# A change to a kernel

A Trainium2 kernel in Tile for eight cores. Each change is traced through the code before it is run; then its result is given, and at the end why.

## The inputs

From the reference program:

~~~python
kernel_name = 'mk_macaron_d1_jaxref_r8_1e8380'
~~~

The reference program's inputs, by name, type and shape, before any split over the cores:

~~~text
L0_attn_x: bfloat16 [32, 256, 128]
L0_attn_in_w1: bfloat16 [512, 128]
L0_attn_conv_w1: bfloat16 [256, 1, 4]
L0_attn_conv_b1: bfloat16 [256]
L0_attn_xp_w1: bfloat16 [40, 256]
L0_attn_dtp_w1: bfloat16 [256, 8]
L0_attn_dtp_b1: bfloat16 [256]
L0_attn_A_log1: bfloat16 [256, 16]
L0_attn_Dvec1: bfloat16 [256]
L0_attn_out_w1: bfloat16 [128, 256]
L0_attn_in_w2: bfloat16 [512, 128]
L0_attn_conv_w2: bfloat16 [256, 1, 4]
L0_attn_conv_b2: bfloat16 [256]
L0_attn_xp_w2: bfloat16 [40, 256]
L0_attn_dtp_w2: bfloat16 [256, 8]
L0_attn_dtp_b2: bfloat16 [256]
L0_attn_A_log2: bfloat16 [256, 16]
L0_attn_Dvec2: bfloat16 [256]
L0_attn_out_w2: bfloat16 [128, 256]
L0_ffn_gate_w: bfloat16 [8, 128]
L0_ffn_wg: bfloat16 [8, 512, 128]
L0_ffn_wu: bfloat16 [8, 512, 128]
L0_ffn_wd: bfloat16 [8, 128, 512]
~~~

## The kernel

This version passes the check below.

~~~python
import numpy as np
from concourse import mybir
import concourse.bass as bass
AF = mybir.ActivationFunctionType
ALU = mybir.AluOpType
AX = mybir.AxisListType
BF = mybir.dt.bfloat16
F32 = mybir.dt.float32
NB, L, H = 4, 256, 128
E, I = 8, 512
DI, NS, K = 256, 16, 4
P = 128
def input_shard_spec():
    return {"L0_attn_x": (("core_a", "core_b", "hbm"), None, None)}
def kernel(tc, ins, outs):
    nc = tc.nc
    V, S, G, T = nc.vector, nc.scalar, nc.gpsimd, nc.tensor
    x_in = ins["L0_attn_x"]
    out = outs[0]
    ident_d = nc.inline_tensor(np.eye(P, dtype=np.float32), name="ident_c")
    anti_d = nc.inline_tensor(np.ascontiguousarray(np.eye(P, dtype=np.float32)[::-1]), name="anti_c")
    from contextlib import ExitStack
    es = ExitStack()
    cp = es.enter_context(tc.sbuf_pool(name="const", bufs=1))
    wp = es.enter_context(tc.sbuf_pool(name="work", bufs=2))
    pp = es.enter_context(tc.psum_pool(name="ps", bufs=2))
    dp = es.enter_context(tc.tile_pool(name="dram", bufs=2, space=bass.MemoryType.DRAM))
    ph = {}
    def psum(shape, dt=F32):
        return pp.tile(shape, dt, name="mm", tag="mm")
    identf = cp.tile([P, P], F32, name="identf")
    antif = cp.tile([P, P], F32, name="antif")
    ident = cp.tile([P, P], BF, name="ident")
    anti = cp.tile([P, P], BF, name="anti")
    nc.sync.dma_start(out=identf[:], in_=ident_d[:, :])
    nc.scalar.dma_start(out=antif[:], in_=anti_d[:, :])
    V.tensor_copy(ident[:], identf[:])
    V.tensor_copy(anti[:], antif[:])
    ones1 = cp.tile([P, 1], F32, name="ones1")
    V.memset(ones1[:], 1.0)
    mhalf = cp.tile([P, 4], F32, name="mhalf")
    V.memset(mhalf[:], -0.5)
    sel_d = nc.inline_tensor(np.repeat(np.eye(8, dtype=np.float32)[:, :, None], P, axis=2), name="sel_c")
    sel = cp.tile([8, 8, P], BF, name="sel")
    x_sb = []
    for b in range(NB):
        xb = cp.tile([P, 2, H], BF, name=f"xb{b}")
        xf = cp.tile([P, 2, H], F32, name=f"xf{b}")
        nc.sync.dma_start(out=xb[:], in_=x_in[b].rearrange("(p k) h -> p k h", k=2))
        V.tensor_copy(xf[:], xb[:])
        x_sb.append(xf)
    gate_n = cp.tile([E, H], BF, name="gate_n")
    nc.sync.dma_start(out=gate_n[:], in_=ins["L0_ffn_gate_w"][:, :])
    gateT = cp.tile([H, E], BF, name="gateT")
    tp = psum([P, 1024], BF)
    T.transpose(tp[:, :E], gate_n[:], ident[:E, :E])
    V.tensor_copy(gateT[:], tp[:, :E])
    wgT = cp.tile([H, E, I], BF, name="wgT")
    wuT = cp.tile([H, E, I], BF, name="wuT")
    wdT = cp.tile([P, E, 4, H], BF, name="wdT")
    def load_expert(e):
        wgn = ph['w'].tile([P, 4, H], BF, name="wgn", bufs=3)
        wun = ph['w'].tile([P, 4, H], BF, name="wun", bufs=3)
        wdn = ph['w'].tile([H, I], BF, name="wdn", bufs=3)
        nc.sync.dma_start(out=wgn[:], in_=ins["L0_ffn_wg"][e].rearrange("(p c) h -> p c h", c=4))
        nc.scalar.dma_start(out=wun[:], in_=ins["L0_ffn_wu"][e].rearrange("(p c) h -> p c h", c=4))
        nc.sync.dma_start(out=wdn[:], in_=ins["L0_ffn_wd"][e])
        t1 = psum([P, 1024], BF)
        for c in range(4):
            T.transpose(t1[:, c * P:(c + 1) * P], wgn[:, c], ident[:])
        for c in range(4):
            T.transpose(t1[:, 512 + c * P:512 + (c + 1) * P], wun[:, c], ident[:])
        V.tensor_copy(wgT[:, e], t1[:, :512])
        S.copy(wuT[:, e], t1[:, 512:])
        t2 = psum([P, 1024], BF)
        wv = wdn[:].rearrange("h (p c) -> h c p", c=4)
        for c in range(4):
            T.transpose(t2[:, c * P:(c + 1) * P], wv[:, c], ident[:])
        V.tensor_copy(wdT[:, e], t2[:, :512].rearrange("p (c h) -> p c h", c=4))
    M = []
    def load_mamba(s):
        m = {}
        inw = ph['w'].tile([P, 4, H], BF, name="inw")
        nc.sync.dma_start(out=inw[:], in_=ins["L0_attn_in_w" + s].rearrange("(c p) h -> p c h", p=P))
        small = ph['w'].tile([P, 2, 31], BF, name="small")
        for (nm, lo, w) in (("conv_w", 0, 4), ("conv_b", 4, 1), ("dtp_w", 5, 8), ("dtp_b", 13, 1),
                            ("A_log", 14, 16), ("Dvec", 30, 1)):
            a = ins["L0_attn_" + nm + s]
            src = a.rearrange("(c p) -> p c", p=P).unsqueeze(2) if len(a.shape) == 1 else (
                a.rearrange("(c p) o k -> p c (o k)", p=P) if len(a.shape) == 3 else a.rearrange("(c p) k -> p c k", p=P))
            nc.scalar.dma_start(out=small[:, :, lo:lo + w], in_=src, allow_slow_non_contiguous=True)
        smf = cp.tile([P, 2, 31], F32, name="smf" + s)
        V.tensor_copy(smf[:], small[:])
        m["sm"] = smf
        A = cp.tile([P, 2, NS], F32, name="A" + s)
        S.activation(A[:], smf[:, :, 14:30], AF.Exp)
        V.tensor_scalar(A[:], A[:], -1.0, None, ALU.mult)
        m["A"] = A
        xpn = ph['w'].tile([40, DI], BF, name="xpn")
        nc.sync.dma_start(out=xpn[:], in_=ins["L0_attn_xp_w" + s][:, :])
        ouw = ph['w'].tile([P, DI], BF, name="ouw")
        nc.sync.dma_start(out=ouw[:], in_=ins["L0_attn_out_w" + s][:, :])
        cw = ph['w'].tile([P, 2, 4, H], BF, name="cw")
        for h in range(2):
            for k in range(4):
                V.tensor_scalar(cw[:, h, k], inw[:, h], smf[:, h, k:k + 1], None, ALU.mult)
        xiT = cp.tile([H, 2, 4, P], BF, name="xiT" + s)
        t1 = psum([P, 1024], BF)
        for h in range(2):
            for k in range(4):
                T.transpose(t1[:, (h * 4 + k) * P:(h * 4 + k + 1) * P], cw[:, h, k], ident[:])
        S.copy(xiT[:].rearrange("p a b c -> p (a b c)"), t1[:])
        zT = cp.tile([H, 2, P], BF, name="zT" + s)
        outT = cp.tile([P, 2, H], BF, name="outT" + s)
        xpT = cp.tile([P, 2, 40], BF, name="xpT" + s)
        dtT = ph['w'].tile([8, 2, P], BF, name="dtT")
        t2 = psum([P, 1024], BF)
        for h in range(2):
            T.transpose(t2[:, h * P:(h + 1) * P], inw[:, 2 + h], ident[:])
            T.transpose(t2[:, 256 + h * P:256 + (h + 1) * P], ouw[:, h * P:(h + 1) * P], ident[:])
            T.transpose(t2[:, 512 + h * 40:512 + (h + 1) * 40], xpn[:, h * P:(h + 1) * P], ident[:40, :40])
            T.transpose(t2[:8, 640 + h * P:640 + (h + 1) * P], small[:, h, 5:13], ident[:])
        V.tensor_copy(zT[:].rearrange("p a b -> p (a b)"), t2[:, :256])
        V.tensor_copy(outT[:].rearrange("p a b -> p (a b)"), t2[:, 256:512])
        V.tensor_copy(xpT[:].rearrange("p a b -> p (a b)"), t2[:, 512:592])
        V.tensor_copy(dtT[:].rearrange("p a b -> p (a b)"), t2[:8, 640:896])
        t3 = psum([P, 512])
        for h in range(2):
            T.matmul(t3[:, h * 256:(h + 1) * 256], xpn[:8, h * P:(h + 1) * P], dtT[:].rearrange("p a b -> p (a b)"),
                     start=True, stop=True)
        wdt = cp.tile([P, 2, DI], BF, name="wdt" + s)
        V.tensor_copy(wdt[:].rearrange("p a b -> p (a b)"), t3[:])
        dD = cp.tile([P, 2, P], BF, name="dD" + s)
        for h in range(2):
            V.tensor_scalar(dD[:, h], ident[:], smf[:, h, 30:31], None, ALU.mult)
        m.update(xiT=xiT, zT=zT, outT=outT, xpT=xpT, wdt=wdt, dD=dD)
        M.append(m)
    def layernorm(p):
        st = wp.tile([P, 4, 6], F32, name="st")
        mv = wp.tile([P, 4, 2], F32, name="mv")
        rs = wp.tile([P, 4], F32, name="rs")
        xn = wp.tile([P, 4, H], BF, name="xn", bufs=3)
        for k in range(4):
            V.bn_stats(st[:, k], x_sb[2 * p + k // 2][:, k % 2])
        for k in range(4):
            V.bn_aggr(mv[:, k], st[:, k])
        V.tensor_scalar(rs[:], mv[:, :, 1], 1e-5, None, ALU.add)
        G.tensor_tensor(rs[:], rs[:], mhalf[:], ALU.pow)
        for k in range(4):
            V.tensor_scalar(xn[:, k], x_sb[2 * p + k // 2][:, k % 2], mv[:, k, 0:1], rs[:, k:k + 1],
                            ALU.subtract, ALU.mult)
        return xn
    def route(p, fast):
        xnT = wp.tile([H, 4, P], BF, name="xnT")
        tx = psum([P, 1024], BF)
        xn = layernorm(p)
        for k in range(4):
            T.transpose(tx[:, k * P:(k + 1) * P], xn[:, k], ident[:])
        S.copy(xnT[:].rearrange("p a b -> p (a b)"), tx[:, :512])
        lg_ps = psum([P, 512])
        for k in range(4):
            T.matmul(lg_ps[:, k * 8:(k + 1) * 8], xnT[:, k], gateT[:], start=True, stop=True)
        sh = [P, 4, 8]
        lg = wp.tile(sh, F32, name="lg")
        V.tensor_copy(lg[:].rearrange("p a b -> p (a b)"), lg_ps[:, :32])
        srt = wp.tile(sh, F32, name="srt")
        for k in range(4):
            V.max(srt[:, k], lg[:, k])
        df = wp.tile([P, 4], F32, name="df")
        V.tensor_tensor(df[:], srt[:, :, 0], srt[:, :, 1], ALU.subtract)
        S.activation(df[:], df[:], AF.Tanh, scale=0.5)
        m1 = wp.tile(sh, F32, name="m1")
        V.tensor_tensor(m1[:], lg[:], srt[:, :, 0:1].broadcast_to(sh), ALU.is_ge)
        m2 = wp.tile(sh, F32, name="m2")
        V.tensor_tensor(m2[:], lg[:], srt[:, :, 1:2].broadcast_to(sh), ALU.is_ge)
        w2 = wp.tile([P, 4], F32, name="w2")
        V.tensor_scalar(w2[:], df[:], -0.25, 0.25, ALU.mult, ALU.add)
        V.tensor_scalar(df[:], df[:], 0.5, None, ALU.mult)
        V.tensor_tensor(m1[:], m1[:], df[:].unsqueeze(2).broadcast_to(sh), ALU.mult)
        V.tensor_tensor(m2[:], m2[:], w2[:].unsqueeze(2).broadcast_to(sh), ALU.mult)
        w = wp.tile(sh, BF, name="w")
        V.tensor_tensor(w[:], m1[:], m2[:], ALU.add)
        wt_ps = psum([P, 1024], BF)
        for k in range(4):
            T.transpose(wt_ps[:8, k * P:(k + 1) * P], w[:, k], ident[:])
        wt = wp.tile([8, 512], BF, name="wt")
        V.tensor_copy(wt[:], wt_ps[:8, :512])
        xw = ph['w'].tile([H, 8, 512], BF, name="xw", bufs=2)
        xv = xnT[:].rearrange("p a b -> p (a b)")
        if fast < E:
            wt_d = dp.tile([8, 512], BF, name="wt_d")
            nc.sync.dma_start(out=wt_d[:], in_=wt[:])
            wrep = ph['w'].tile([P, 8, 512], BF, name="wrep", bufs=1)
            nc.sync.dma_start(out=wrep[:, fast:], in_=wt_d[fast:].unsqueeze(0).broadcast_to([P, 8 - fast, 512]))
        for e in range(E):
            if e < fast:
                wr_ps = psum([P, 512])
                T.matmul(wr_ps[:], sel[:, e], wt[:], start=True, stop=True)
                V.tensor_tensor(xw[:, e], wr_ps[:], xv, ALU.mult)
            else:
                G.tensor_tensor(xw[:, e], wrep[:, e], xv, ALU.mult)
        return xv, xw
    def moe(p, mp, rt):
        xv, xw = rt
        acc = mp.tile([P, 4, H], F32, name="acc", bufs=2)
        for e in range(E):
            for ic in range(4):
                g = mp.tile([P, 512], F32, name="g", bufs=2)
                u = mp.tile([P, 512], F32, name="u", bufs=2)
                T.matmul(g[:], wgT[:, e, ic * P:(ic + 1) * P], xv, start=True, stop=True)
                T.matmul(u[:], wuT[:, e, ic * P:(ic + 1) * P], xw[:, e], start=True, stop=True)
                sg = ph['w'].tile([P, 512], BF, name="sg", bufs=3)
                S.activation(sg[:], g[:], AF.Silu)
                hd = ph['w'].tile([P, 512], BF, name="hd", bufs=3)
                V.tensor_tensor(hd[:], sg[:], u[:], ALU.mult)
                for k in range(4):
                    T.matmul(acc[:, k], hd[:, k * P:(k + 1) * P], wdT[:, e, ic],
                             start=(e == 0 and ic == 0 and k == 0), stop=(e == E - 1 and ic == 3),
                             skip_group_check=True)
                yield
        for i in range(2):
            xb = x_sb[2 * p + i]
            V.tensor_tensor(xb[:], xb[:], acc[:, 2 * i:2 * i + 2], ALU.add)
        yield
    D = []
    for r in range(2):
        D.append(dict(
            xc=cp.tile([P, 2, 2, 512], BF, name=f"xc{r}"), sz=cp.tile([P, 2, 2, 512], BF, name=f"sz{r}"),
            dl=cp.tile([P, 2, 2, 512], F32, name=f"dl{r}"), ds=cp.tile([P, 2, 512], F32, name=f"ds{r}"),
            du=cp.tile([P, 2, 2, 512], BF, name=f"du{r}"), cbu=cp.tile([P, 2, 512], BF, name=f"cbu{r}"),
            bc=dp.tile([32, 2, 512], BF, name=f"bc{r}", bufs=1)))
    ones16 = cp.tile([16, P], BF, name="ones16")
    V.memset(ones16[:], 1.0)
    xns = {}
    def pre(p, r):
        c0 = p * 256
        if r == 0:
            xns[p] = layernorm(p)
            yield
        if True:
            m, d = M[r], D[r]
            sm = m["sm"]
            tx = psum([P, 2, 2, P])
            for i in range(2):
                for k in range(2):
                    T.matmul(tx[:, k, i], xns[p][:, 2 * i + (k if r == 0 else 1 - k)], ident[:] if r == 0 else anti[:],
                             start=True, stop=True)
            xT = wp.tile([H, 2, 2, 2 + P], BF, name="xT")
            G.memset(xT[:, :, :, 0:2], 0.0)
            S.copy(xT[:, :, :, 2:], tx[:])
            yield
            for h in range(2):
                xc_ps = psum([P, 2, 2, P])
                for q in range(2):
                    for tap in range(4):
                        o = q - 3 + tap
                        T.matmul(xc_ps[:, q], m["xiT"][:, h, tap], xT[:, o % 2, :, 2 + o // 2:2 + o // 2 + P],
                                 start=(tap == 0), stop=(tap == 3))
                S.activation(d["xc"][:, h, :, c0:c0 + 256], xc_ps[:].rearrange("p a b c -> p a (b c)"), AF.Silu,
                             bias=sm[:, h, 4:5])
                z_ps = psum([P, 2, 2, P])
                for q in range(2):
                    T.matmul(z_ps[:, q], m["zT"][:, h], xT[:, q, :, 2:], start=True, stop=True)
                S.activation(d["sz"][:, h, :, c0:c0 + 256], z_ps[:].rearrange("p a b c -> p a (b c)"), AF.Silu)
                yield
            xs = [d["xc"][:, kk, :, c0:c0 + 256] for kk in range(2)]
            bc_ps = psum([P, 2, 256])
            for kk in range(2):
                T.matmul(bc_ps[:32], m["xpT"][:, kk, 8:40], xs[kk], start=(kk == 0), stop=(kk == 1))
            bc = wp.tile([32, 2, 256], BF, name="bc")
            S.copy(bc[:], bc_ps[:32])
            nc.sync.dma_start(out=d["bc"][:, :, c0:c0 + 256], in_=bc[:])
            c_ps = psum([P, 512])
            for kk in range(2):
                T.matmul(c_ps[:16, :256], m["xpT"][:, kk, 24:40], d["xc"][:, kk, 0, c0:c0 + 256],
                         start=(kk == 0), stop=(kk == 1))
            cb = wp.tile([16, 256], BF, name="cb")
            V.tensor_tensor(cb[:], bc[:16, 0], c_ps[:16, :256], ALU.mult)
            yield
            cb_ps = psum([P, 512])
            T.matmul(cb_ps[:, :256], ones16[:], cb[:], start=True, stop=True)
            cbr = wp.tile([P, 256], BF, name="cbr", bufs=4)
            S.copy(cbr[:], cb_ps[:, :256])
            d[f"cbr{p}"] = cbr
            yield
    def gates(p, r):
        c0 = p * 256
        m, d = M[r], D[r]
        sm = m["sm"]
        for h in range(2):
            dl_ps = psum([P, 2, 256])
            for kk in range(2):
                T.matmul(dl_ps[:], m["wdt"][:, kk, h * P:(h + 1) * P], d["xc"][:, kk, :, c0:c0 + 256],
                         start=(kk == 0), stop=(kk == 1))
            lo = wp.tile([P, 2, 256], F32, name="lo")
            V.tensor_scalar(lo[:], dl_ps[:], sm[:, h, 13:14], 30.0, ALU.add, ALU.min)
            S.activation(lo[:], lo[:], AF.Exp)
            S.activation(lo[:], lo[:], AF.Ln, bias=ones1[:])
            dl = d["dl"][:, h, :, c0:c0 + 256]
            V.scalar_tensor_tensor(dl, dl_ps[:], sm[:, h, 13:14], lo[:], ALU.add, ALU.max)
            V.tensor_tensor(d["du"][:, h, :, c0:c0 + 256], dl, d["xc"][:, h, :, c0:c0 + 256], ALU.mult)
            G.tensor_tensor(d["ds"][:, h, c0:c0 + 256], d["dl"][:, h, 0, c0:c0 + 256], d["dl"][:, h, 1, c0:c0 + 256],
                            ALU.add)
            G.tensor_tensor(d["cbu"][:, h, c0:c0 + 256], d["du"][:, h, 0, c0:c0 + 256], d[f"cbr{p}"][:], ALU.mult)
            yield
    def core(r, sp):
        m, d = M[r], D[r]
        A = m["A"]
        ygs = []
        for h in range(2):
            y_ps = sp.tile([P, 2, 512], F32, name="y", bufs=1)
            T.matmul(y_ps[:, 0], m["dD"][:, h], d["xc"][:, h, 0], start=True, stop=False)
            T.matmul(y_ps[:, 1], m["dD"][:, h], d["xc"][:, h, 1], start=True, stop=False)
            for q in range(8):
                n0 = 2 * q
                br = ph['w'].tile([P, 2, 2, 512], BF, name="br", bufs=2)
                cr = ph['w'].tile([P, 2, 2, 512], BF, name="cr", bufs=3)
                nc.sync.dma_start(out=br[:], in_=d["bc"][n0:n0 + 2].unsqueeze(0).broadcast_to([P, 2, 2, 512]))
                nc.sync.dma_start(out=cr[:, :, 1], in_=d["bc"][16 + n0:18 + n0, 1].unsqueeze(0).broadcast_to([P, 2, 512]))
                nc.sync.dma_start(out=cr[:, :, 0, 0:511],
                                  in_=d["bc"][16 + n0:18 + n0, 0, 1:512].unsqueeze(0).broadcast_to([P, 2, 511]))
                pd = ph['w'].tile([P, 2, 512], F32, name="pd", bufs=3)
                ao = ph['w'].tile([P, 2, 512], BF, name="ao", bufs=3)
                ae = ph['w'].tile([P, 2, 512], BF, name="ae", bufs=3)
                for n in range(2):
                    sc = A[:, h, n0 + n:n0 + n + 1]
                    S.activation(ao[:, n], d["dl"][:, h, 1], AF.Exp, scale=sc)
                    S.activation(pd[:, n], d["ds"][:, h], AF.Exp, scale=sc)
                    S.activation(ae[:, n, 0:511], d["dl"][:, h, 0, 1:512], AF.Exp, scale=sc)
                G.memset(pd[:].rearrange("p n (b j) -> p n b j", b=NB)[:, :, :, 0:1], 0.0)
                G.memset(ae[:].rearrange("p n (b j) -> p n b j", b=NB)[:, :, :, 127:128], 0.0)
                z = ph['w'].tile([P, 2, 2, 512], BF, name="z", bufs=3)
                V.tensor_tensor(z[:], br[:], d["du"][:, h].unsqueeze(1).broadcast_to([P, 2, 2, 512]), ALU.mult)
                v = ph['w'].tile([P, 2, 512], BF, name="v", bufs=3)
                V.tensor_tensor(v[:], ao[:], z[:, :, 0], ALU.mult)
                db = sp.tile([P, 2, 512], F32, name="db", bufs=2)
                for n in range(2):
                    T.matmul(db[:, n], ident[:], z[:, n, 1], start=True, stop=False)
                    T.matmul(db[:, n], ident[:], v[:, n], start=False, stop=True)
                hs = ph['w'].tile([P, 2, 512], BF, name="hs", bufs=3)
                V.tensor_tensor_scan(hs[:].rearrange("p a b -> p (a b)"), pd[:].rearrange("p a b -> p (a b)"),
                                     db[:].rearrange("p a b -> p (a b)"), 0.0, ALU.mult, ALU.add)
                to = ph['w'].tile([P, 2, 512], BF, name="to", bufs=3)
                t1 = ph['w'].tile([P, 2, 512], BF, name="t1", bufs=3)
                te = ph['w'].tile([P, 2, 512], BF, name="te", bufs=3)
                G.tensor_tensor(to[:], hs[:], cr[:, :, 1], ALU.mult)
                V.tensor_tensor(t1[:], hs[:], ae[:], ALU.mult)
                G.tensor_tensor(te[:, :, 0:511], t1[:, :, 0:511], cr[:, :, 0, 0:511], ALU.mult)
                for n in range(2):
                    last = q == 7 and n == 1
                    T.matmul(y_ps[:, 1], ident[:], to[:, n], start=False, stop=last)
                    T.matmul(y_ps[:, 0, 1:512], ident[:], te[:, n, 0:511], start=False, stop=False, skip_group_check=True)
                yield
            T.matmul(y_ps[:, 0], ident[:], d["cbu"][:, h], start=False, stop=True)
            yg = ph['w'].tile([P, 2, 512], BF, name="yg", bufs=2)
            V.tensor_tensor(yg[:], y_ps[:], d["sz"][:, h], ALU.mult)
            ygs.append(yg)
        for p in range(2):
            o_ps = psum([P, 4, H])
            for i in range(2):
                for k in range(2):
                    for h in range(2):
                        c = (2 * p + i) * P
                        T.matmul(o_ps[:, 2 * i + k], ygs[h][:, k, c:c + P], m["outT"][:, h], start=(h == 0), stop=(h == 1))
            for i in range(2):
                xb = x_sb[2 * p + i]
                V.tensor_tensor(xb[:], xb[:], o_ps[:, 2 * i:2 * i + 2], ALU.add)
    def finish(b):
        mine = cp.tile([P, 2 * H], BF, name=f"mine{b}")
        V.tensor_copy(mine[:], x_sb[b][:].rearrange("p a b -> p (a b)"))
        every = ph['w'].tile([P, 8, 2 * H], BF, name="every", bufs=1)
        with tc.collective(replica_groups=[list(range(8))], shared_outs=[every[:]], sems=1) as cc:
            (recv,) = cc.sems
            cc.remote_dma_broadcast_einops(every[:], mine[:], remote_sem=recv, repeat="R p f -> S p R f")
            cc.wait_inc(recv, 16, acquire=[every[:]])
        ov = out.rearrange("(r b) (p k) h -> b p r (k h)", b=NB, k=2)
        nc.sync.dma_start(out=ov[b], in_=every[:])
    def drain(*gens):
        live = list(gens)
        while live:
            for g in list(live):
                try:
                    next(g)
                except StopIteration:
                    live.remove(g)
    from itertools import chain
    with tc.psum_pool(name="moe1", bufs=2) as mp, tc.sbuf_pool(name="moe1s", bufs=2) as ph["w"]:
        sel_f = ph["w"].tile([8, 8, P], F32, name="sel_f", bufs=1)
        nc.scalar.dma_start(out=sel_f[:], in_=sel_d[:, :, :])
        G.tensor_copy(sel[:], sel_f[:])
        load_expert(0)
        rt = [route(0, 3)]
        m0 = moe(0, mp, rt[0])
        for e in range(1, E):
            load_expert(e)
            for _ in range(4):
                next(m0)
        rt.append(route(1, 0))
        drain(m0)
        load_mamba("1")
        load_mamba("2")
        drain(moe(1, mp, rt[1]), pre(0, 0))
    drain(pre(1, 0))
    with tc.psum_pool(name="ssm", bufs=1, reuse_waits="tile") as sp, tc.sbuf_pool(name="ssms", bufs=2, reuse_waits="tile") as ph["w"]:
        drain(gates(0, 0), gates(1, 0))
        c0 = core(0, sp)
        next(c0)
        next(c0)
        drain(chain(pre(0, 1), pre(1, 1), gates(0, 1), gates(1, 1)), c0)
        drain(core(1, sp))
    with tc.psum_pool(name="moe2", bufs=2, reuse_waits="tile") as mp, tc.sbuf_pool(name="moe2s", bufs=2, reuse_waits="tile") as ph["w"]:
        for p in range(2):
            drain(moe(p, mp, route(p, 3 - 3 * p)))
            for i in range(2):
                finish(2 * p + i)
    es.close()
~~~

## The check

Each version is built for the chip and then run in the instruction-level simulator with its race detector on. The run must end, and the outputs must be finite and agree with the reference within bounds. A version can fail by a data race, a semaphore race, a deadlock, NaN or inf, wrong values, a read of memory that it has not written, or a refusal by the build. The simulator fills memory that was never written with NaN and refuses most reads of bytes that still belong to an earlier tile. Tile gives a tile its slot at its first write; tiles of one tag take their slots in the order in which the code first writes them, while other ready work may be reordered; a deadlock over slots is found when the kernel is built. The race detector takes semaphore waits and drains, with what follows from them, as order. Queue order serves between TensorE's matmuls and transposes, except in the row-tile case below; on another engine it does not order a compute instruction's write after an earlier compute instruction's read, whatever the distance. It also counts as data races, when nothing orders them, two engines on one PSUM bank and 32-partition quadrant, reads included; two matmuls from different row tiles of one tiling mode into one bank and quadrant; and two Pool instructions in which different Q7 cores both read or both write the same 16 partitions, the cores being counted from each operand's start partition. A wait on an engine's compute instruction covers its earlier compute instructions. Most reads of SBUF or PSUM bytes last written under another tensor's name are refused, padding included.

## Change 1, to the kernel above

~~~diff
--- before.py
+++ after.py
@@ -23,8 +23,11 @@
     es = ExitStack()
     cp = es.enter_context(tc.sbuf_pool(name="const", bufs=1))
     wp = es.enter_context(tc.sbuf_pool(name="work", bufs=2))
+    rp = es.enter_context(tc.sbuf_pool(name="route", bufs=2))
     pp = es.enter_context(tc.psum_pool(name="ps", bufs=2))
     dp = es.enter_context(tc.tile_pool(name="dram", bufs=2, space=bass.MemoryType.DRAM))
+    from itertools import chain
+    from contextlib import nullcontext
     ph = {}
     def psum(shape, dt=F32):
         return pp.tile(shape, dt, name="mm", tag="mm")
@@ -135,71 +138,98 @@
             V.tensor_scalar(dD[:, h], ident[:], smf[:, h, 30:31], None, ALU.mult)
         m.update(xiT=xiT, zT=zT, outT=outT, xpT=xpT, wdt=wdt, dD=dD)
         M.append(m)
-    def layernorm(p):
+    def layernorm(p, box):
         st = wp.tile([P, 4, 6], F32, name="st")
         mv = wp.tile([P, 4, 2], F32, name="mv")
         rs = wp.tile([P, 4], F32, name="rs")
         xn = wp.tile([P, 4, H], BF, name="xn", bufs=3)
+        box.append(xn)
         for k in range(4):
             V.bn_stats(st[:, k], x_sb[2 * p + k // 2][:, k % 2])
         for k in range(4):
             V.bn_aggr(mv[:, k], st[:, k])
         V.tensor_scalar(rs[:], mv[:, :, 1], 1e-5, None, ALU.add)
         G.tensor_tensor(rs[:], rs[:], mhalf[:], ALU.pow)
+        yield
         for k in range(4):
             V.tensor_scalar(xn[:, k], x_sb[2 * p + k // 2][:, k % 2], mv[:, k, 0:1], rs[:, k:k + 1],
                             ALU.subtract, ALU.mult)
-        return xn
-    def route(p, fast):
-        xnT = wp.tile([H, 4, P], BF, name="xnT")
+    def route(p, fast, res):
+        xnT = rp.tile([H, 4, P], BF, name="xnT")
+        xn_box = []
+        yield from layernorm(p, xn_box)
+        xn = xn_box[0]
+        yield
         tx = psum([P, 1024], BF)
-        xn = layernorm(p)
         for k in range(4):
             T.transpose(tx[:, k * P:(k + 1) * P], xn[:, k], ident[:])
+        yield
         S.copy(xnT[:].rearrange("p a b -> p (a b)"), tx[:, :512])
+        yield
         lg_ps = psum([P, 512])
         for k in range(4):
             T.matmul(lg_ps[:, k * 8:(k + 1) * 8], xnT[:, k], gateT[:], start=True, stop=True)
+        yield
         sh = [P, 4, 8]
         lg = wp.tile(sh, F32, name="lg")
         V.tensor_copy(lg[:].rearrange("p a b -> p (a b)"), lg_ps[:, :32])
         srt = wp.tile(sh, F32, name="srt")
         for k in range(4):
             V.max(srt[:, k], lg[:, k])
-        df = wp.tile([P, 4], F32, name="df")
-        V.tensor_tensor(df[:], srt[:, :, 0], srt[:, :, 1], ALU.subtract)
-        S.activation(df[:], df[:], AF.Tanh, scale=0.5)
         m1 = wp.tile(sh, F32, name="m1")
-        V.tensor_tensor(m1[:], lg[:], srt[:, :, 0:1].broadcast_to(sh), ALU.is_ge)
         m2 = wp.tile(sh, F32, name="m2")
-        V.tensor_tensor(m2[:], lg[:], srt[:, :, 1:2].broadcast_to(sh), ALU.is_ge)
-        w2 = wp.tile([P, 4], F32, name="w2")
-        V.tensor_scalar(w2[:], df[:], -0.25, 0.25, ALU.mult, ALU.add)
-        V.tensor_scalar(df[:], df[:], 0.5, None, ALU.mult)
-        V.tensor_tensor(m1[:], m1[:], df[:].unsqueeze(2).broadcast_to(sh), ALU.mult)
-        V.tensor_tensor(m2[:], m2[:], w2[:].unsqueeze(2).broadcast_to(sh), ALU.mult)
         w = wp.tile(sh, BF, name="w")
-        V.tensor_tensor(w[:], m1[:], m2[:], ALU.add)
+        if fast:
+            df = wp.tile([P, 4], F32, name="df")
+            V.tensor_tensor(df[:], srt[:, :, 0], srt[:, :, 1], ALU.subtract)
+            S.activation(df[:], df[:], AF.Tanh, scale=0.5)
+            V.tensor_tensor(m1[:], lg[:], srt[:, :, 0:1].broadcast_to(sh), ALU.is_ge)
+            V.tensor_tensor(m2[:], lg[:], srt[:, :, 1:2].broadcast_to(sh), ALU.is_ge)
+            yield
+            w2 = wp.tile([P, 4], F32, name="w2")
+            V.tensor_scalar(w2[:], df[:], -0.25, 0.25, ALU.mult, ALU.add)
+            V.tensor_scalar(df[:], df[:], 0.5, None, ALU.mult)
+            V.tensor_tensor(m1[:], m1[:], df[:].unsqueeze(2).broadcast_to(sh), ALU.mult)
+            V.tensor_tensor(m2[:], m2[:], w2[:].unsqueeze(2).broadcast_to(sh), ALU.mult)
+            V.tensor_tensor(w[:], m1[:], m2[:], ALU.add)
+        else:
+            V.tensor_tensor(m1[:], lg[:], srt[:, :, 0:1].broadcast_to(sh), ALU.subtract)
+            S.activation(m1[:], m1[:], AF.Exp)
+            V.tensor_tensor(m2[:], lg[:], srt[:, :, 1:2].broadcast_to(sh), ALU.is_ge)
+            yield
+            V.tensor_tensor(m1[:], m1[:], m2[:], ALU.mult)
+            sm_ = wp.tile([P, 4], F32, name="sm_")
+            V.tensor_reduce(sm_[:], m1[:], AX.X, ALU.add)
+            V.tensor_scalar(sm_[:], sm_[:], 2.0, None, ALU.mult)
+            V.reciprocal(sm_[:], sm_[:])
+            V.tensor_tensor(w[:], m1[:], sm_[:].unsqueeze(2).broadcast_to(sh), ALU.mult)
+        yield
         wt_ps = psum([P, 1024], BF)
         for k in range(4):
             T.transpose(wt_ps[:8, k * P:(k + 1) * P], w[:, k], ident[:])
+        yield
         wt = wp.tile([8, 512], BF, name="wt")
         V.tensor_copy(wt[:], wt_ps[:8, :512])
-        xw = ph['w'].tile([H, 8, 512], BF, name="xw", bufs=2)
+        xw = rp.tile([H, 8, 512], BF, name="xw")
         xv = xnT[:].rearrange("p a b -> p (a b)")
+        res.append((xv, xw))
         if fast < E:
             wt_d = dp.tile([8, 512], BF, name="wt_d")
             nc.sync.dma_start(out=wt_d[:], in_=wt[:])
-            wrep = ph['w'].tile([P, 8, 512], BF, name="wrep", bufs=1)
+            wrep = rp.tile([P, 8, 512], BF, name="wrep", bufs=1)
             nc.sync.dma_start(out=wrep[:, fast:], in_=wt_d[fast:].unsqueeze(0).broadcast_to([P, 8 - fast, 512]))
+        yield
+        yield
         for e in range(E):
             if e < fast:
                 wr_ps = psum([P, 512])
                 T.matmul(wr_ps[:], sel[:, e], wt[:], start=True, stop=True)
                 V.tensor_tensor(xw[:, e], wr_ps[:], xv, ALU.mult)
-            else:
+            elif fast:
                 G.tensor_tensor(xw[:, e], wrep[:, e], xv, ALU.mult)
-        return xv, xw
+            elif e % 4 == 0:
+                V.tensor_tensor(xw[:, e:e + 4], wrep[:, e:e + 4], xv.unsqueeze(1).broadcast_to([P, 4, 512]), ALU.mult)
+                yield
     def moe(p, mp, rt):
         xv, xw = rt
         acc = mp.tile([P, 4, H], F32, name="acc", bufs=2)
@@ -210,7 +240,7 @@
                 T.matmul(g[:], wgT[:, e, ic * P:(ic + 1) * P], xv, start=True, stop=True)
                 T.matmul(u[:], wuT[:, e, ic * P:(ic + 1) * P], xw[:, e], start=True, stop=True)
                 sg = ph['w'].tile([P, 512], BF, name="sg", bufs=3)
-                S.activation(sg[:], g[:], AF.Silu)
+                ph['silu'] = S.activation(sg[:], g[:], AF.Silu)
                 hd = ph['w'].tile([P, 512], BF, name="hd", bufs=3)
                 V.tensor_tensor(hd[:], sg[:], u[:], ALU.mult)
                 for k in range(4):
@@ -222,149 +252,263 @@
             xb = x_sb[2 * p + i]
             V.tensor_tensor(xb[:], xb[:], acc[:, 2 * i:2 * i + 2], ALU.add)
         yield
-    D = []
-    for r in range(2):
-        D.append(dict(
-            xc=cp.tile([P, 2, 2, 512], BF, name=f"xc{r}"), sz=cp.tile([P, 2, 2, 512], BF, name=f"sz{r}"),
-            dl=cp.tile([P, 2, 2, 512], F32, name=f"dl{r}"), ds=cp.tile([P, 2, 512], F32, name=f"ds{r}"),
-            du=cp.tile([P, 2, 2, 512], BF, name=f"du{r}"), cbu=cp.tile([P, 2, 512], BF, name=f"cbu{r}"),
-            bc=dp.tile([32, 2, 512], BF, name=f"bc{r}", bufs=1)))
+    D = {}
+    for p in range(2):
+        for r in range(2):
+            D[p, r] = dict(
+                xc=cp.tile([P, 2, 2, 256], BF, name=f"xc{p}{r}"), sz=cp.tile([P, 2, 2, 256], BF, name=f"sz{p}{r}"),
+                cbr=cp.tile([P, 256], BF, name=f"cbr{p}{r}"),
+                bc=dp.tile([32, 2, 256], BF, name=f"bc{p}{r}", bufs=1))
     ones16 = cp.tile([16, P], BF, name="ones16")
     V.memset(ones16[:], 1.0)
     xns = {}
+    def pre_tx(p, r):
+        tx = psum([P, 2, 2, P])
+        for i in range(2):
+            for k in range(2):
+                T.matmul(tx[:, k, i], xns[p][0][:, 2 * i + (k if r == 0 else 1 - k)], ident[:] if r == 0 else anti[:],
+                         start=True, stop=True)
+        return tx
+    def pre_xt(p, r, tx):
+        xT = wp.tile([H, 2, 2, 2 + P], BF, name="xT")
+        G.memset(xT[:, :, :, 0:2], 0.0)
+        S.copy(xT[:, :, :, 2:], tx[:])
+        D[p, r]["xT"] = xT
+    def pre_xc(p, r, h, ps):
+        m, xT = M[r], D[p, r]["xT"]
+        xc_ps = ps([P, 2, 2, P])
+        for q in range(2):
+            for tap in range(4):
+                o = q - 3 + tap
+                T.matmul(xc_ps[:, 1 - q], m["xiT"][:, h, tap], xT[:, o % 2, :, 2 + o // 2:2 + o // 2 + P],
+                         start=(tap == 0), stop=(tap == 3))
+        return lambda: S.activation(D[p, r]["xc"][:, h], xc_ps[:].rearrange("p a b c -> p a (b c)"), AF.Silu,
+                                    bias=m["sm"][:, h, 4:5])
+    def pre_z(p, r, h, ps):
+        m, xT = M[r], D[p, r]["xT"]
+        z_ps = ps([P, 2, 2, P])
+        for q in range(2):
+            T.matmul(z_ps[:, 1 - q], m["zT"][:, h], xT[:, q, :, 2:], start=True, stop=True)
+        return lambda: S.activation(D[p, r]["sz"][:, h], z_ps[:].rearrange("p a b c -> p a (b c)"), AF.Silu)
+    def pre_bc(p, r):
+        m, d = M[r], D[p, r]
+        bc_ps = psum([P, 2, 256])
+        for kk in range(2):
+            T.matmul(bc_ps[:32], m["xpT"][:, kk, 8:40], d["xc"][:, kk], start=(kk == 0), stop=(kk == 1))
+        c_ps = psum([P, 512])
+        for kk in range(2):
+            T.matmul(c_ps[:16, :256], m["xpT"][:, kk, 24:40], d["xc"][:, kk, 1], start=(kk == 0), stop=(kk == 1))
+        yield
+        bc = wp.tile([32, 2, 256], BF, name="bc")
+        S.copy(bc[:], bc_ps[:32])
+        nc.sync.dma_start(out=d["bc"][:], in_=bc[:])
+        cb = wp.tile([16, 256], BF, name="cb")
+        V.tensor_tensor(cb[:], bc[:16, 1], c_ps[:16, :256], ALU.mult)
+        yield
+        cb_ps = psum([P, 512])
+        T.matmul(cb_ps[:, :256], ones16[:], cb[:], start=True, stop=True)
+        yield
+        S.copy(d["cbr"][:], cb_ps[:, :256])
     def pre(p, r):
-        c0 = p * 256
         if r == 0:
-            xns[p] = layernorm(p)
+            xns[p] = []
+            yield from layernorm(p, xns[p])
+        pre_xt(p, r, pre_tx(p, r))
+        yield
+        for h in range(2):
+            pre_xc(p, r, h, psum)()
+            pre_z(p, r, h, psum)()
             yield
-        if True:
-            m, d = M[r], D[r]
-            sm = m["sm"]
-            tx = psum([P, 2, 2, P])
-            for i in range(2):
-                for k in range(2):
-                    T.matmul(tx[:, k, i], xns[p][:, 2 * i + (k if r == 0 else 1 - k)], ident[:] if r == 0 else anti[:],
-                             start=True, stop=True)
-            xT = wp.tile([H, 2, 2, 2 + P], BF, name="xT")
-            G.memset(xT[:, :, :, 0:2], 0.0)
-            S.copy(xT[:, :, :, 2:], tx[:])
-            yield
-            for h in range(2):
-                xc_ps = psum([P, 2, 2, P])
-                for q in range(2):
-                    for tap in range(4):
-                        o = q - 3 + tap
-                        T.matmul(xc_ps[:, q], m["xiT"][:, h, tap], xT[:, o % 2, :, 2 + o // 2:2 + o // 2 + P],
-                                 start=(tap == 0), stop=(tap == 3))
-                S.activation(d["xc"][:, h, :, c0:c0 + 256], xc_ps[:].rearrange("p a b c -> p a (b c)"), AF.Silu,
-                             bias=sm[:, h, 4:5])
-                z_ps = psum([P, 2, 2, P])
-                for q in range(2):
-                    T.matmul(z_ps[:, q], m["zT"][:, h], xT[:, q, :, 2:], start=True, stop=True)
-                S.activation(d["sz"][:, h, :, c0:c0 + 256], z_ps[:].rearrange("p a b c -> p a (b c)"), AF.Silu)
-                yield
-            xs = [d["xc"][:, kk, :, c0:c0 + 256] for kk in range(2)]
-            bc_ps = psum([P, 2, 256])
-            for kk in range(2):
-                T.matmul(bc_ps[:32], m["xpT"][:, kk, 8:40], xs[kk], start=(kk == 0), stop=(kk == 1))
-            bc = wp.tile([32, 2, 256], BF, name="bc")
-            S.copy(bc[:], bc_ps[:32])
-            nc.sync.dma_start(out=d["bc"][:, :, c0:c0 + 256], in_=bc[:])
-            c_ps = psum([P, 512])
-            for kk in range(2):
-                T.matmul(c_ps[:16, :256], m["xpT"][:, kk, 24:40], d["xc"][:, kk, 0, c0:c0 + 256],
-                         start=(kk == 0), stop=(kk == 1))
-            cb = wp.tile([16, 256], BF, name="cb")
-            V.tensor_tensor(cb[:], bc[:16, 0], c_ps[:16, :256], ALU.mult)
-            yield
-            cb_ps = psum([P, 512])
-            T.matmul(cb_ps[:, :256], ones16[:], cb[:], start=True, stop=True)
-            cbr = wp.tile([P, 256], BF, name="cbr", bufs=4)
-            S.copy(cbr[:], cb_ps[:, :256])
-            d[f"cbr{p}"] = cbr
-            yield
+        yield from pre_bc(p, r)
     def gates(p, r):
-        c0 = p * 256
-        m, d = M[r], D[r]
+        m, d = M[r], D[p, r]
         sm = m["sm"]
+        d["dl"] = dlt = wp.tile([P, 1028], F32, name="dl")
+        d["ds"] = ds = wp.tile([P, 2, 256], F32, name="ds")
+        d["du"] = du = wp.tile([P, 2, 2, 256], BF, name="du")
+        d["cbu"] = cbu = wp.tile([P, 2, 256], BF, name="cbu")
+        G.memset(dlt[:, 1024:1028], 0.0)
+        dps = []
         for h in range(2):
             dl_ps = psum([P, 2, 256])
             for kk in range(2):
-                T.matmul(dl_ps[:], m["wdt"][:, kk, h * P:(h + 1) * P], d["xc"][:, kk, :, c0:c0 + 256],
-                         start=(kk == 0), stop=(kk == 1))
+                T.matmul(dl_ps[:], m["wdt"][:, kk, h * P:(h + 1) * P], d["xc"][:, kk], start=(kk == 0), stop=(kk == 1))
+            dps.append(dl_ps)
+        yield
+        los = []
+        for h in range(2):
             lo = wp.tile([P, 2, 256], F32, name="lo")
-            V.tensor_scalar(lo[:], dl_ps[:], sm[:, h, 13:14], 30.0, ALU.add, ALU.min)
-            S.activation(lo[:], lo[:], AF.Exp)
-            S.activation(lo[:], lo[:], AF.Ln, bias=ones1[:])
-            dl = d["dl"][:, h, :, c0:c0 + 256]
-            V.scalar_tensor_tensor(dl, dl_ps[:], sm[:, h, 13:14], lo[:], ALU.add, ALU.max)
-            V.tensor_tensor(d["du"][:, h, :, c0:c0 + 256], dl, d["xc"][:, h, :, c0:c0 + 256], ALU.mult)
-            G.tensor_tensor(d["ds"][:, h, c0:c0 + 256], d["dl"][:, h, 0, c0:c0 + 256], d["dl"][:, h, 1, c0:c0 + 256],
-                            ALU.add)
-            G.tensor_tensor(d["cbu"][:, h, c0:c0 + 256], d["du"][:, h, 0, c0:c0 + 256], d[f"cbr{p}"][:], ALU.mult)
-            yield
-    def core(r, sp):
-        m, d = M[r], D[r]
-        A = m["A"]
-        ygs = []
-        for h in range(2):
-            y_ps = sp.tile([P, 2, 512], F32, name="y", bufs=1)
-            T.matmul(y_ps[:, 0], m["dD"][:, h], d["xc"][:, h, 0], start=True, stop=False)
-            T.matmul(y_ps[:, 1], m["dD"][:, h], d["xc"][:, h, 1], start=True, stop=False)
-            for q in range(8):
-                n0 = 2 * q
-                br = ph['w'].tile([P, 2, 2, 512], BF, name="br", bufs=2)
-                cr = ph['w'].tile([P, 2, 2, 512], BF, name="cr", bufs=3)
-                nc.sync.dma_start(out=br[:], in_=d["bc"][n0:n0 + 2].unsqueeze(0).broadcast_to([P, 2, 2, 512]))
-                nc.sync.dma_start(out=cr[:, :, 1], in_=d["bc"][16 + n0:18 + n0, 1].unsqueeze(0).broadcast_to([P, 2, 512]))
-                nc.sync.dma_start(out=cr[:, :, 0, 0:511],
-                                  in_=d["bc"][16 + n0:18 + n0, 0, 1:512].unsqueeze(0).broadcast_to([P, 2, 511]))
-                pd = ph['w'].tile([P, 2, 512], F32, name="pd", bufs=3)
-                ao = ph['w'].tile([P, 2, 512], BF, name="ao", bufs=3)
-                ae = ph['w'].tile([P, 2, 512], BF, name="ae", bufs=3)
-                for n in range(2):
-                    sc = A[:, h, n0 + n:n0 + n + 1]
-                    S.activation(ao[:, n], d["dl"][:, h, 1], AF.Exp, scale=sc)
-                    S.activation(pd[:, n], d["ds"][:, h], AF.Exp, scale=sc)
-                    S.activation(ae[:, n, 0:511], d["dl"][:, h, 0, 1:512], AF.Exp, scale=sc)
-                G.memset(pd[:].rearrange("p n (b j) -> p n b j", b=NB)[:, :, :, 0:1], 0.0)
-                G.memset(ae[:].rearrange("p n (b j) -> p n b j", b=NB)[:, :, :, 127:128], 0.0)
-                z = ph['w'].tile([P, 2, 2, 512], BF, name="z", bufs=3)
-                V.tensor_tensor(z[:], br[:], d["du"][:, h].unsqueeze(1).broadcast_to([P, 2, 2, 512]), ALU.mult)
-                v = ph['w'].tile([P, 2, 512], BF, name="v", bufs=3)
-                V.tensor_tensor(v[:], ao[:], z[:, :, 0], ALU.mult)
-                db = sp.tile([P, 2, 512], F32, name="db", bufs=2)
-                for n in range(2):
-                    T.matmul(db[:, n], ident[:], z[:, n, 1], start=True, stop=False)
-                    T.matmul(db[:, n], ident[:], v[:, n], start=False, stop=True)
-                hs = ph['w'].tile([P, 2, 512], BF, name="hs", bufs=3)
-                V.tensor_tensor_scan(hs[:].rearrange("p a b -> p (a b)"), pd[:].rearrange("p a b -> p (a b)"),
-                                     db[:].rearrange("p a b -> p (a b)"), 0.0, ALU.mult, ALU.add)
-                to = ph['w'].tile([P, 2, 512], BF, name="to", bufs=3)
-                t1 = ph['w'].tile([P, 2, 512], BF, name="t1", bufs=3)
-                te = ph['w'].tile([P, 2, 512], BF, name="te", bufs=3)
-                G.tensor_tensor(to[:], hs[:], cr[:, :, 1], ALU.mult)
-                V.tensor_tensor(t1[:], hs[:], ae[:], ALU.mult)
-                G.tensor_tensor(te[:, :, 0:511], t1[:, :, 0:511], cr[:, :, 0, 0:511], ALU.mult)
-                for n in range(2):
-                    last = q == 7 and n == 1
-                    T.matmul(y_ps[:, 1], ident[:], to[:, n], start=False, stop=last)
-                    T.matmul(y_ps[:, 0, 1:512], ident[:], te[:, n, 0:511], start=False, stop=False, skip_group_check=True)
-                yield
-            T.matmul(y_ps[:, 0], ident[:], d["cbu"][:, h], start=False, stop=True)
-            yg = ph['w'].tile([P, 2, 512], BF, name="yg", bufs=2)
-            V.tensor_tensor(yg[:], y_ps[:], d["sz"][:, h], ALU.mult)
-            ygs.append(yg)
-        for p in range(2):
-            o_ps = psum([P, 4, H])
-            for i in range(2):
-                for k in range(2):
-                    for h in range(2):
-                        c = (2 * p + i) * P
-                        T.matmul(o_ps[:, 2 * i + k], ygs[h][:, k, c:c + P], m["outT"][:, h], start=(h == 0), stop=(h == 1))
-            for i in range(2):
-                xb = x_sb[2 * p + i]
-                V.tensor_tensor(xb[:], xb[:], o_ps[:, 2 * i:2 * i + 2], ALU.add)
+            V.tensor_scalar(lo[:], dps[h][:], sm[:, h, 13:14], 30.0, ALU.add, ALU.min)
+            los.append(lo)
+        with tc.issue_after(ph["silu"].ins) if (p, r) == (0, 0) else nullcontext():
+            for h in range(2):
+                S.activation(los[h][:], los[h][:], AF.Exp)
+            for h in range(2):
+                S.activation(los[h][:], los[h][:], AF.Ln, bias=ones1[:])
+        yield
+        for h in range(2):
+            dl = dlt[:, h * 512:(h + 1) * 512].rearrange("p (s j) -> p s j", s=2)
+            V.scalar_tensor_tensor(dl, dps[h][:], sm[:, h, 13:14], los[h][:], ALU.add, ALU.max)
+            V.tensor_tensor(du[:, h], dl, d["xc"][:, h], ALU.mult)
+            G.tensor_tensor(ds[:, h], dl[:, 0], dl[:, 1], ALU.add)
+            G.tensor_tensor(cbu[:, h], du[:, h, 1], d["cbr"][:], ALU.mult)
+    def fetch_b(p, r, h, q):
+        n0 = 4 * q
+        d = D[p, r]
+        br = ph['w'].tile([P, 4, 2, 256], BF, name="br", bufs=2)
+        nc.sync.dma_start(out=br[:], in_=d["bc"][n0:n0 + 4].unsqueeze(0).broadcast_to([P, 4, 2, 256]))
+        return dict(p=p, r=r, h=h, q=q, d=d, br=br)
+    def fetch_c(t):
+        n0, d = 4 * t["q"], t["d"]
+        t["cr"] = cr = ph['w'].tile([P, 4, 2, 256], BF, name="cr", bufs=3)
+        nc.sync.dma_start(out=cr[:, :, 0], in_=d["bc"][16 + n0:20 + n0, 0].unsqueeze(0).broadcast_to([P, 4, 256]))
+        nc.sync.dma_start(out=cr[:, :, 1, 0:255],
+                          in_=d["bc"][16 + n0:20 + n0, 1, 1:256].unsqueeze(0).broadcast_to([P, 4, 255]))
+    def exps(t):
+        h, n0, d = t["h"], 4 * t["q"], t["d"]
+        A = M[t["r"]]["A"]
+        t["aa"] = aa = ph['w'].tile([P, 4, 2, 256], BF, name="aa", bufs=4)
+        t["pd"] = pd = ph['w'].tile([P, 4, 256], F32, name="pd", bufs=3)
+        dl = d["dl"][:, h * 512:h * 512 + 514].rearrange("p (s j) -> p s j", s=2)[:, :, 0:256]
+        for n in range(4):
+            S.activation(aa[:, n], dl, AF.Exp, scale=A[:, h, n0 + n:n0 + n + 1])
+        for n in range(4):
+            S.activation(pd[:, n], d["ds"][:, h], AF.Exp, scale=A[:, h, n0 + n:n0 + n + 1])
+    def cut(t):
+        G.memset(t["pd"][:].rearrange("p n (b j) -> p n b j", b=2)[:, :, :, 0:1], 0.0)
+        G.memset(t["aa"][:].rearrange("p n s (b j) -> p n s b j", b=2)[:, :, 1, :, 127:128], 0.0)
+    def weigh_z(t):
+        t["z"] = z = ph['w'].tile([P, 4, 2, 256], BF, name="z", bufs=2)
+        du = t["d"]["du"][:, t["h"]].rearrange("p s j -> p (s j)")
+        V.tensor_tensor(z[:].rearrange("p n s j -> p n (s j)"), t["br"][:].rearrange("p n s j -> p n (s j)"),
+                        du.unsqueeze(1).broadcast_to([P, 4, 512]), ALU.mult)
+    def weigh_v(t):
+        t["v"] = v = ph['w'].tile([P, 4, 256], BF, name="v", bufs=2)
+        V.tensor_tensor(v[:], t["aa"][:, :, 0], t["z"][:, :, 1], ALU.mult)
+    def pairsum(t, sp):
+        t["db"] = db = sp.tile([P, 4, 256], F32, name="db", bufs=2)
+        for n in range(0, 4, 2):
+            T.matmul(db[:, n:n + 2], ident[:], t["z"][:, n:n + 2, 0], start=True, stop=False)
+        for n in range(0, 4, 2):
+            T.matmul(db[:, n:n + 2], ident[:], t["v"][:, n:n + 2], start=False, stop=True)
+    def scan(t):
+        t["hs"] = hs = ph['w'].tile([P, 4, 256], BF, name="hs", bufs=2)
+        V.tensor_tensor_scan(hs[:].rearrange("p a b -> p (a b)"), t["pd"][:].rearrange("p a b -> p (a b)"),
+                             t["db"][:].rearrange("p a b -> p (a b)"), 0.0, ALU.mult, ALU.add)
+        t["to"] = to = ph['w'].tile([P, 4, 256], BF, name="to", bufs=2)
+        G.tensor_tensor(to[:], hs[:], t["cr"][:, :, 0], ALU.mult)
+    def carry(t):
+        t["t1"] = t1 = ph['w'].tile([P, 4, 256], BF, name="t1", bufs=2)
+        t["te"] = te = ph['w'].tile([P, 4, 256], BF, name="te", bufs=2)
+        V.tensor_tensor(t1[:], t["hs"][:], t["aa"][:, :, 1], ALU.mult)
+        G.tensor_tensor(te[:, :, 0:255], t1[:, :, 0:255], t["cr"][:, :, 1, 0:255], ALU.mult)
+    cur = {}
+    def emit_y(t, sp):
+        r, h, q, d = t["r"], t["h"], t["q"], t["d"]
+        if q == 0:
+            cur["y"] = sp.tile([P, 2, 256], F32, name="y", bufs=1)
+            T.matmul(cur["y"][:], M[r]["dD"][:, h], d["xc"][:, h], start=True, stop=False, skip_group_check=True)
+        y_ps = cur["y"]
+        for n in range(4):
+            T.matmul(y_ps[:, 0], ident[:], t["to"][:, n], start=False, stop=q == 3 and n == 3, skip_group_check=True)
+        for n in range(4):
+            T.matmul(y_ps[:, 1, 1:256], ident[:], t["te"][:, n, 0:255], start=False, stop=False, skip_group_check=True)
+        if q == 3:
+            T.matmul(y_ps[:, 1], ident[:], d["cbu"][:, h], start=False, stop=True, skip_group_check=True)
+    def gate_y(t):
+        yg = ph['w'].tile([P, 2, 256], BF, name="yg", bufs=4)
+        V.tensor_tensor(yg[:], cur["y"][:], t["d"]["sz"][:, t["h"]], ALU.mult)
+        t["d"]["yg", t["h"]] = yg
+    def out_proj(p, r):
+        o_ps = psum([P, 4, H])
+        for i in range(2):
+            for k in range(2):
+                for h in range(2):
+                    T.matmul(o_ps[:, 2 * i + k], D[p, r]["yg", h][:, 1 - k, i * P:(i + 1) * P], M[r]["outT"][:, h],
+                             start=(h == 0), stop=(h == 1))
+        yield
+        for i in range(2):
+            xb = x_sb[2 * p + i]
+            V.tensor_tensor(xb[:], xb[:], o_ps[:, 2 * i:2 * i + 2], ALU.add)
+    def pre_late(p, sp):
+        def ps3(shape, dt=F32):
+            return sp.tile(shape, dt, name="sd", bufs=1)
+        txs = [pre_tx(p, r) for r in range(2)]
+        yield
+        for r in range(2):
+            pre_xt(p, r, txs[r])
+        yield
+        a = [pre_xc(p, 0, 0, psum), pre_xc(p, 0, 1, psum), pre_xc(p, 1, 0, ps3)]
+        yield
+        a[0]()
+        f = pre_xc(p, 1, 1, psum)
+        a[1]()
+        g = pre_z(p, 0, 0, psum)
+        a[2]()
+        a = pre_z(p, 0, 1, ps3)
+        f()
+        f = pre_z(p, 1, 0, psum)
+        g()
+        g = pre_z(p, 1, 1, psum)
+        a()
+        f()
+        g()
+        yield
+        yield from pre_bc(p, 0)
+        yield from gates(p, 0)
+        yield from pre_bc(p, 1)
+        yield from gates(p, 1)
+    def core(sp, rt):
+        U = [(p, r, h, q) for p in range(2) for r in range(2) for h in range(2) for q in range(4)]
+        N = len(U)
+        u = {}
+        side = chain(gates(0, 1), pre_late(1, sp))
+        tail = []
+        for i in range(3):
+            u[i] = fetch_b(*U[i])
+            if i < 2:
+                fetch_c(u[i])
+            exps(u[i])
+            if i < 2:
+                weigh_z(u[i])
+                weigh_v(u[i])
+                pairsum(u[i], sp)
+        cut(u[0])
+        for i in range(N + 1):
+            if i + 3 < N:
+                u[i + 3] = fetch_b(*U[i + 3])
+                exps(u[i + 3])
+            if i + 2 < N:
+                fetch_c(u[i + 2])
+            if i < N:
+                scan(u[i])
+                if i + 1 < N:
+                    cut(u[i + 1])
+            if i + 2 < N:
+                weigh_z(u[i + 2])
+            if i < N:
+                carry(u[i])
+            if i + 2 < N:
+                weigh_v(u[i + 2])
+            if i >= 1:
+                t = u[i - 1]
+                emit_y(t, sp)
+                if i + 2 < N:
+                    pairsum(u[i + 2], sp)
+                if t["q"] == 3:
+                    gate_y(t)
+                    if t["h"] == 1:
+                        tail.append(out_proj(t["p"], t["r"]))
+                        if (t["p"], t["r"]) == (0, 1):
+                            tail.append(route(0, 0, rt))
+            elif i + 2 < N:
+                pairsum(u[i + 2], sp)
+            next(side, None)
+            while tail and next(tail[0], 0) == 0:
+                tail.pop(0)
+        for g in tail:
+            for _ in g:
+                pass
     def finish(b):
         mine = cp.tile([P, 2 * H], BF, name=f"mine{b}")
         V.tensor_copy(mine[:], x_sb[b][:].rearrange("p a b -> p (a b)"))
@@ -383,34 +527,42 @@
                     next(g)
                 except StopIteration:
                     live.remove(g)
-    from itertools import chain
+    def run(g):
+        for _ in g:
+            pass
+    EN = mybir.EngineType
     with tc.psum_pool(name="moe1", bufs=2) as mp, tc.sbuf_pool(name="moe1s", bufs=2) as ph["w"]:
         sel_f = ph["w"].tile([8, 8, P], F32, name="sel_f", bufs=1)
         nc.scalar.dma_start(out=sel_f[:], in_=sel_d[:, :, :])
         G.tensor_copy(sel[:], sel_f[:])
         load_expert(0)
-        rt = [route(0, 3)]
+        rt = []
+        run(route(0, 3, rt))
         m0 = moe(0, mp, rt[0])
         for e in range(1, E):
             load_expert(e)
             for _ in range(4):
                 next(m0)
-        rt.append(route(1, 0))
+            if e == 3:
+                run(route(1, 1, rt))
         drain(m0)
         load_mamba("1")
         load_mamba("2")
-        drain(moe(1, mp, rt[1]), pre(0, 0))
-    drain(pre(1, 0))
+        drain(moe(1, mp, rt[1]), chain(pre(0, 0), pre(0, 1)))
+    xns[1] = []
+    run(layernorm(1, xns[1]))
+    rt = []
     with tc.psum_pool(name="ssm", bufs=1, reuse_waits="tile") as sp, tc.sbuf_pool(name="ssms", bufs=2, reuse_waits="tile") as ph["w"]:
-        drain(gates(0, 0), gates(1, 0))
-        c0 = core(0, sp)
-        next(c0)
-        next(c0)
-        drain(chain(pre(0, 1), pre(1, 1), gates(0, 1), gates(1, 1)), c0)
-        drain(core(1, sp))
+        run(gates(0, 0))
+        with tc.manual_schedule(engines={EN.PE, EN.Activation, EN.DVE, EN.Pool}):
+            core(sp, rt)
     with tc.psum_pool(name="moe2", bufs=2, reuse_waits="tile") as mp, tc.sbuf_pool(name="moe2s", bufs=2, reuse_waits="tile") as ph["w"]:
-        for p in range(2):
-            drain(moe(p, mp, route(p, 3 - 3 * p)))
-            for i in range(2):
-                finish(2 * p + i)
+        r1 = route(1, 3, rt)
+        m0 = moe(0, mp, rt[0])
+        drain(m0, r1)
+        finish(0)
+        finish(1)
+        drain(moe(1, mp, rt[1]))
+        finish(2)
+        finish(3)
     es.close()
~~~

### Trace

1. Hunks in order.
- New pool `rp` with tags xnT, xw (2 slots) and wrep (1 slot); `chain` and `nullcontext` are imported early.
- `layernorm` and `route` become generators. `route` returns through `res`, gains a softmax branch for `fast == 0`, and uses a four-expert VectorE multiply there.
- `moe` records `ph['silu']`.
- `D` is keyed `(p, r)`; dl, ds, du and cbu move to `wp` (2 slots). The parity order flips: index 0 is odd, index 1 even.
- `pre` is split and `pre_late` added. The core works on 4 states and 256 columns, with PSUM tags db (2), y (1) and sd (1).
- The main program runs `core` under `tc.manual_schedule` on four engines.

2. PSUM banks. `mm` holds 2 banks. In ssm, db `[P,4,256]` fp32 is 4 KiB, so 2 slots take 4 banks; y takes 1 and sd takes 1. The total is 8. moe1 and moe2 have g 2, u 2, acc 2 and mm 2, also 8. Each fits exactly.

3. SBUF during ssm, in bytes.
- `cp`: identity constants and ones1/mhalf 1600, sel 2048, xb 2048, xf 4096, gate 288, expert weights 24576, mamba 2 × 5152 = 10304, D 4 × 4608 = 18432, ones16 256, mine 2048; sum 65696.
- `wp`: layernorm 320 plus xn 3072, small routing tiles 1344, wt 2048, xT 2112, bc 2048, cb 1024, dl 8256, ds 4096, du 4096, cbu 2048, lo 4096; sum 34560.
- `rp`: 2048 + 16384 + 8192 = 26624.
- `ssms`: br 8192, cr 12288, aa 16384, pd 12288, z 8192, and 4096 each for v, hs, to, t1, te and yg; sum 81920.
The total is 208800 against about 212992 (208 KiB usable, per the Trainium skill's SBUF page). It fits with about 4,000 left.

4. Is the parity flip consistent? `xc_ps[:, 1 - q]` and `z_ps[:, 1 - q]` put odd at 0. `pairsum` sums `z[:, n:n+2, 0]` (odd) and v = aa odd × `z[:, :, 1]` (even), as before. `to` uses `cr[:, :, 0]` and lands in `y_ps[:, 0]`; te uses even C shifted by one and lands in `y_ps[:, 1, 1:256]`. cb uses `bc[:16, 1]` with `d["xc"][:, kk, 1]`, cbu uses `du[:, h, 1]`, and `out_proj` takes `1 - k`. All agree.

5. Does the 514-wide view in `exps` read unwritten bytes? Halves are 257 apart: s=0 reads columns h*512 to h*512+255 and s=1 reads h*512+257 to h*512+512. For h=0 the last column is 512, written by h=1 in `gates`; for h=1 it is 1024, written by `G.memset(dlt[:, 1024:1028], 0.0)`. That last product is then zeroed by `cut` at j=127 of each batch. Column 255 of te and of the shifted C is never written and never read (`0:255`). Nothing unwritten is read.

6. Accumulation bits. y's first matmul covers all 512 columns with start, and every later one has `start=False`, so all accumulate. In db each two-state pair fills one bank; starts for n=0 and n=2 hit different banks. In `xc_ps` the second start clears only the bits of a finished group, and the PSUM page says data stays. The sums hold.

7. Timing of side work. `gates(0,1)` uses trips 0 to 2; txs come at trip 2, xT at 3, xc at 4 and 5, `pre_bc(1,0)` at 6 to 9, `gates(1,0)` at 9 to 11, `pre_bc(1,1)` at 11 to 14, `gates(1,1)` at 14 to 16. Needs: `exps(u[8])` at trip 5, `exps(u[16])` at 13, `exps(u[24])` at 21. Every value is traced earlier. bc of (1,0) is stored at trip 7 and fetched at 13.

8. Are slots of dl, du, cbu reused too early? `gates(1,0)` takes the slots of (0,0): the last dl read is `exps(u[7])` at trip 4, du at 5, cbu in `emit_y(u[7])` at trip 8, while cbu is rewritten at 11. For (1,1), `emit_y(u[15])` reads the old cbu at trip 16, and `next(side, None)` comes after it in that trip. PE's read depends on te of trip 15, so Pool's wait is not circular.

9. Slot waits on work traced later, the dangerous kind under a fixed order. pd has 3 slots: at trip i `exps(u[i + 3])` needs pd(i), whose reader `scan(u[i])` is traced afterwards. Could `scan(i)` need something behind that ACT stall? It needs pd(i) (ACT, trip i−3), its cut (Pool, trip i−1) and db(i) (PE, trip i−2). DVE work before it uses aa(i+1) from trip i−2 and side results of earlier trips. All lie ahead of the stall on ACT, so it ends. At i=0 the prologue supplies everything, `cut(u[0])` included; the last such exps is at trip 28 for u[31].

10. Other rings. aa(i+3) replaces aa(i−1), read by `carry` at trip i−1. br(i+3) replaces br(i+1), read at trip i−1. cr(i+2) replaces cr(i−1). z and v (i+2) replace i, consumed by pairsum at i−2. db(i+2) follows `scan(i)` in the same trip. to and te replace i−2, read by `emit_y` at i−1. y follows the previous `gate_y`. All precede their reuse.

11. mm in order. At trip 4 xc takes both slots and sd; at trip 5 each evacuation closure is called before its slot is asked for again. At trip 8 side takes cb_ps, then `out_proj` o_ps. At trip 9 dps[0] follows the cbr copy, but dps[1] needs o_ps, whose DVE adds are traced after it. Circular? The adds need only trip 8's matmuls and DVE work whose inputs PE has already issued; nothing there needs dps[1]. It resolves. From trip 17 `route(0, 0)` has mm alone until trip 29, when `out_proj(1,0)` follows its end.

12. Data order for route. `tail` puts `route(0, 0, rt)` after `out_proj(0, 1)`, so both additions into p=0 precede the statistics. Both layernorms for xns precede `core`, so r=1 still uses the pre-mamba input. xn's fourth and fifth tiles replace finished routing tiles. `rt[0]` exists when moe2 starts; `route(1, 3, rt)` is drained before `rt[1]` is used.

13. Softmax branch: exp(l − max), masked by the top two, divided by twice the sum, gives 0.5·sigmoid(d) and its complement, the tanh form's value. `sm_` is fp32. `wrep` is filled from `fast` and read only from there.

14. Operand legality: Pool touches only SBUF operands (`dl`, `du`, `cbr`, `hs`, `cr`, `t1`), and the scan has one PSUM input. `issue_after(ph["silu"].ins)` orders later ACT work behind an earlier silu, so it closes no cycle.

15. Forecast: a pass. The riskiest new access is the pd reuse under the fixed order, closed by `scan(u[i])` needing only what precedes the stalled `exps(u[i + 3])`. The remaining doubt is a build-time deadlock if the manual schedule is stricter than per-engine order, which the lines do not show; next is the 4 KiB of spare SBUF.

Verdict before the run: it passes the check (chance of passing: 75 in 100).

### Result

The version passed the check.

## Why change 1 passed

A near version read memory that it had not written, or went out of bounds:

~~~text
concourse.bass_interp.WorkerFailure: Worker process crashed during simulation: 1 (exit code 1), 2 (exit code 1), 3 (exit code 1), 4 (exit code 1), 5 (exit code 1), 6 (exit code 1), 7 (exit code 1), 8 (exit code 1)
Worker 1 raised RuntimeError: Attempt to read data for sbuf tensor dl_2333 (id: 430) accessed memory that's potentially conflicting with
- dl_1551 (line 326, id: 264)
(The other workers' errors are in this exception's `raised`, and on stderr.)
~~~

From that version to this one:

~~~diff
--- before.py
+++ after.py
@@ -456,10 +456,12 @@
         yield
         yield from pre_bc(p, 0)
+        yield from gates(p, 0)
         yield from pre_bc(p, 1)
+        yield from gates(p, 1)
     def core(sp, rt):
         U = [(p, r, h, q) for p in range(2) for r in range(2) for h in range(2) for q in range(4)]
         N = len(U)
         u = {}
-        side = chain(gates(0, 1), pre_late(1, sp), gates(1, 0), gates(1, 1))
+        side = chain(gates(0, 1), pre_late(1, sp))
         tail = []
         for i in range(3):
~~~

The place most easily broken is the order between `gates(1, 0)` and the first `exps` that reads its tiles. Tile orders a read behind writes traced earlier, so the writes must stand earlier in the code. `exps(u[16])` is called at trip 13. Here `yield from gates(p, 0)` directly follows `pre_bc(p, 0)`: it starts at trip 9 and writes `dl` and `ds` at trip 11, two trips ahead.

In the near version both gates stood at the end of `side`, behind `pre_bc(1, 1)`. `gates(1, 0)` then began at trip 12, where the only write to `dl` traced was `G.memset(dlt[:, 1024:1028], 0.0)`; its `scalar_tensor_tensor` writes came at trip 14. `exps(u[16])` at trip 13 therefore read a `dl` whose main columns had not been written under that name.

`dl` has two slots in `wp`, so the third tile takes the first one's bytes. That fits the message: `dl_2333`, likely (1, 0), conflicting with `dl_1551`, likely (0, 0). `gates(1, 1)` would write at trip 16 in both versions, ahead of `exps(u[24])` at trip 21. The deciding rule is the checker's refusal of bytes last written under another tensor's name; the trip order comes from the code.

On a chip. No chip run of this version is shown, and a pass in the simulator leaves that open.

The trace in hindsight. The forecast was right. Step 7 decided it: it puts `gates(1,0)` at trips 9 to 11 and `exps(u[16])` at 13, the margin whose loss broke the near version. Step 8 rightly clears the opposite direction, old readers before the slot's new writes. The byte sum recounts to 208800, with about 4,000 left. The final step named pd reuse as riskiest; the near run shows the `dl` order was the one that broke. The pass settles both doubts left open there, the build under `tc.manual_schedule` and the spare SBUF.

To carry over. When a software pipeline feeds its core from a side generator, count at which trip each side tile is written in the code and at which trip the core first reads it; a partial early write, such as a memset of padding, claims the slot without making the rest valid.
